# A change to a kernel

A Trainium2 kernel in raw Bass. Each change is traced through the code before it is run; then its result is given, and at the end why.

## The inputs

From the reference program:

~~~python
kernel_name = 'mk_gps_d1_gnn_r8_a39a78'
~~~

The reference program's inputs, by name, type and shape:

~~~text
x: float32 [6250, 256]
src: int32 [100000]
dst: int32 [100000]
L0_gnn_W: float32 [256, 256]
L0_gnn_conv_bias: float32 [256]
L0_gnn_ln_weight: float32 [256]
L0_gnn_ln_bias: float32 [256]
L0_gnn_prelu_a: float32 [1]
L0_mix_t: float32 [4]
L0_mix_w_qkv: float32 [256, 384]
L0_mix_mem_kv: float32 [2, 4, 32, 4]
L0_mix_w_out: float32 [128, 256]
L0_mix_b_out: float32 [256]
L0_mix_g_out: float32 [256]
L0_mix_g_pre: float32 [256]
L0_ffn_gamma: float32 [256]
L0_ffn_beta: float32 [256]
L0_ffn_Wr: float32 [256, 8]
L0_ffn_br: float32 [8]
L0_ffn_W1: float32 [8, 256, 512]
L0_ffn_b1: float32 [8, 512]
L0_ffn_W2: float32 [8, 512, 256]
L0_ffn_b2: float32 [8, 256]
~~~

## The kernel

This version passes the check below. Parts that the changes do not touch are left out, as marked.

~~~python
import concourse.bass as bass
from concourse import mybir
from contextlib import ExitStack
f32, i32, bf16, f16 = mybir.dt.float32, mybir.dt.int32, mybir.dt.bfloat16, mybir.dt.float16
i16 = mybir.dt.int16
ALU, ACT, AX = mybir.AluOpType, mybir.ActivationFunctionType, mybir.AxisListType
P = 128
N, E, D = 6250, 100000, 256
NX, HID, EPS = 8, 512, 1e-5
HEADS, DH, MEM = 4, 32, 4
KC = D // P
HC = HID // P
T = -(-N // P)
TAIL = N - (T - 1) * P
NP = T * P
GC = 4
GE = GC * P
NG = -(-E // GE)
GH = NG // 2
WIN = 96
NC = NG * GC
OHC = 14
AHC = 28
OHB = NC // AHC
# ... lines 25 to 34 stand in the diff
RUNS = [(min(g0 for (g0, _), k in zip(DBLK, DWB) if k == d), max(g1 for (_, g1), k in zip(DBLK, DWB) if k == d), d)
        for d in sorted(set(DWB))]
assert all((d - 1) * -(-WIN // d) < WIN for d in DWB) and list(DWB) == sorted(DWB) and T * DW <= 512
GQ = NG - ND
FIRST = (1 - GQ) % 4
ZR = 6
WC = 2
NWC = -(-T // WC)
ACCW = N + P
assert ACCW >= (N // WIN + 1) * WIN and ND < GH and NG == 2 * GH and NG == 4 * T and NC % (2 * OHC) == 0 and T % 4 == 1
PADNODE = 8191
SW = -(-N // WIN)
NTILE = (2 * N + NX * (P - 1)) // P
NSTEP = NTILE + 1
assert (NTILE - 1) % 4 == 0
IB = 7
NB = 7
assert 2 * T == 2 * NB * IB
UN = 4
U = T // UN
W1ROW = KC * HID + HC
PIECE = 250
NPIECE = N // PIECE
SPAN = 2 * PIECE
NSPAN = -(-N // SPAN)
assert NPIECE * PIECE == N
SLAB = 4 * P
NSLAB = -(-T // 4)
NPAIR = -(-T // 2)
def build(nc, a_x, a_src, a_dst, a_gw, a_cb, a_lnw, a_lnb, a_pre, a_wqkv, a_mk, a_mv, a_wout, a_bout,
          a_gout, a_gpre, a_gamma, a_beta, a_wr, a_br, a_w1, a_w2, a_b2, a_out):
    table = nc.dram_tensor("table", (N, D), f32, kind="Internal").ap()
    outside = nc.dram_tensor("outside", (P, NC), f32, kind="Internal").ap()
    ntable = nc.dram_tensor("ntable", (N, D + 2), f32, kind="Internal").ap()
    dflat = nc.dram_tensor("dflat", (NP,), f32, kind="Internal").ap()
    with ExitStack() as ctx:
        def sb(name, shape, dt=f32):
            return ctx.enter_context(nc.sbuf_tensor(name, shape, dt))
        def semaphore(phase, name):
            phase.append(nc.alloc_semaphore(name))
            return phase[-1]
        def over(phase):
            nc.clear_and_free_semaphores(phase)
            nc.all_engine_barrier()
        R1 = sb("R1", [P, T * D])
        R2 = sb("R2", [P, KC * NP])
        R3 = sb("R3", [P, KC * ACCW])
        RG = sb("RG", [P, 4 * W1ROW])
        x_all = R1[:, 0:T * D].rearrange("p (t f) -> p t f", f=D)
# ... lines 84 to 90 stand in the diff
            lo = (t - t % 2) * P
            return halved(zT[:, t % 2, lo:lo + D])
        def halved(ap):
            return ap.rearrange("p (k n) -> p k n", k=KC)
        acc = R3[:, :].rearrange("p (k n) -> p k n", k=KC)
        grows = RG[:, 0:16 * D].rearrange("p (s f) -> p s f", f=D)
        dstrel = sb("dstrel", [P, NG + 1, GC])
        dslow = R1[:, T * P:T * P + NC].rearrange("p (g c) -> p g c", c=GC)
        dall = R1[:, 0:N]
        gw = RG[:, 4 * D:6 * D].rearrange("p (k n) -> p k n", k=KC)
        fstats = RG[:, 6 * D:6 * D + KC * NPIECE * 6].rearrange("p (k i s) -> p k i s", k=KC, s=6)
        stats = RG[:, 9 * D:9 * D + 6 * T].rearrange("p (t s) -> p t s", s=6)
        mv = RG[:, 9 * D + 6 * T:9 * D + 8 * T].rearrange("p (t s) -> p t s", s=2)
        srci = sb("srci", [P, NG, GC], i32)
        base_i = sb("base_i", [1, NG], i32)
        off_i = sb("off_i", [1, GC, GH], i32)
        first_i = sb("first_i", [1, GH], i32)
        slo = sb("slo", [P, MD])
        iokey = sb("iokey", [P, T * DW], f16)
        ohk = sb("ohk", [P, 2, T * DW], bf16)
        ohs = sb("ohs", [P, 3, P], bf16)
        zrow = sb("zrow", [P, ZR, D])
        vsl = sb("vsl", [P, 2, P + 1])
        flag_i = sb("flag_i", [1, 1], i32)
        ident = sb("ident", [P, P])
        ones = sb("ones", [P, P])
        tri = sb("tri", [P, P])
        iwin = sb("iwin", [P, P])
        valid = sb("valid", [P, 1])
        wqkv = sb("wqkv", [P, KC, 384])
        gpre = sb("gpre", [P, KC])
        gamma = sb("gamma", [P, KC])
        beta = sb("beta", [P, KC])
        wr = sb("wr", [P, KC, NX])
        wout = sb("wout", [P, D])
        cw = wout
        bout = sb("bout", [P, D])
        gout = sb("gout", [P, D])
        pre = sb("pre", [P, 1])
        cbf, lnwf, lnbf = (RG[:, 16 * D + KC * k:16 * D + KC * (k + 1)] for k in range(3))
        brr = sb("brr", [P, NX])
        mk = sb("mk", [P, MEM])
        mvv = sb("mvv", [P, MEM])
        deg = sb("deg", [P, T])
        dinv = sb("dinv", [P, T])
        rstd = sb("rstd", [P, T])
        zs_s = sb("zs_s", [P, T])
        zs_b = sb("zs_b", [P, T])
        cq = sb("cq", [P, T])
        x1s = sb("x1s", [P, T])
        x1b = sb("x1b", [P, T])
        ssq = sb("ssq", [P, T])
        sa = sb("sa", [P, T])
        sc = sb("sc", [P, T])
        sd = sb("sd", [P, T])
        slot = sb("slot", [P, 4, D])
        slotb = sb("slotb", [P, 2, D])
        ksl = sb("ksl", [P, 2, P])
        esl = sb("esl", [P, 2, P])
        qsl = esl
        qtl = vsl[:, :, 0:P]
        small = sb("small", [P, 64])
        S_t = sb("S_t", [P, 2, GC, WIN])
        idxb = small[:, 56:60].bitcast(i32)
        ps = [ctx.enter_context(nc.psum_tensor(f"ps{i}", [P, 512], f32)) for i in range(8)]
        def window(k):
            return ps[k][:, 0:KC * WIN].rearrange("p (h w) -> p h w", h=KC)
        class Chain:
            def __init__(self, eng, s, start=0):
                self.eng, self.s, self.n = eng, s, start
            def done(self, ins):
                self.n = self.n + 1
                ins.then_inc(self.s, 1)
                self.eng.wait_ge(self.s, self.n)
        zflat = zrow[:, :, :].rearrange("p s f -> p (s f)")
        sflat = slot[:, :, :].rearrange("p s f -> p (s f)")
        dst_ld = zflat[:, 0:1024].bitcast(i32).rearrange("p (h e) -> p h e", h=2)
        dstf = zflat[:, 0:1024].rearrange("p (h e) -> p h e", h=2)
        src_ld = R3[:, 0:1024].bitcast(i32).rearrange("p (h e) -> p h e", h=2)
        srcf = R3[:, 0:1024].rearrange("p (h e) -> p h e", h=2)
        ends = R3[:, 1024:1024 + NC].bitcast(i32)
        hiI = R3[:, 2000:2000 + NC].bitcast(i32)
        loI = R3[:, 3000:3000 + NC].bitcast(i32)
        hiB = R3[:, 4000:4000 + NC // 2].bitcast(bf16)
        loB = R3[:, 4500:4500 + NC // 2].bitcast(bf16)
        relf = R3[:, 11600:12624].rearrange("p (h e) -> p h e", h=2)
        tmpf = sflat[:, 0:1024].rearrange("p (h e) -> p h e", h=2)
        dT = RG[:, 2048:2048 + NC].rearrange("p (g c) -> p g c", c=GC)
        slowT = RG[:, 2848:2848 + NC].rearrange("p (g c) -> p g c", c=GC)
        iox = RG[:, 0:P * AHC // 2].bitcast(bf16).rearrange("p (j c) -> p j c", c=AHC)
        ohlo = [R2[:, 2500 * k:2500 * k + P * AHC // 2].bitcast(bf16).rearrange("p (j c) -> p j c", c=AHC)
                for k in range(OHR)]
        ohhi = [R2[:, 2500 * k + 1800:2500 * k + 1800 + T * AHC // 2].bitcast(bf16).rearrange("p (j c) -> p j c", c=AHC)
                for k in range(OHR)]
        zeroB = slotb[:, 0, 0:P // 2].bitcast(bf16)
# ... lines 186 to 192 stand in the diff
        iokey_i = S_t[:, :, :, :].rearrange("p s c w -> p (s c w)").bitcast(i32)[:, 0:T * DW]
        FULL = GH * GE
        TWICE = 2 * FULL - E
        assert 0 <= TWICE < GE
        ZD, ZA = 3, 2
        ZG = ZD + ZA
        NZG = -(-(T - 1) // ZG)
        def dve_tiles(g):
            return [t for t in range(g * ZG, min(g * ZG + ZG, T)) if t % ZG < ZD]
        def act_tiles(g):
            return [t for t in range(g * ZG, min(g * ZG + ZG, T)) if t % ZG >= ZD]
        def made(tiles, t):
            return sum(len(tiles(g)) for g in range(t // ZG)) + len([u for u in tiles(t // ZG) if u <= t])
        def pair(p):
            return range(2 * p, min(2 * p + 2, T))
        EARLY = 2
        BY_DVE = 17
        later = []
        got = [semaphore(later, f"a_rows{k}") for k in range(16)]
        phase = []
        with nc.Block(no_gpsimd_drain=True) as block:
            pads = semaphore(phase, "p_pads")
            w_end = semaphore(phase, "p_edge_ends_in")
            d_in = semaphore(phase, "p_dst_in")
            e_in = semaphore(phase, "p_src_in")
            x_in = [semaphore(phase, f"p_x_in{k}") for k in range(7)]
            w_in = semaphore(phase, "p_weights_in")
            iw_ok = semaphore(phase, "p_iota")
            id_ok = semaphore(phase, "p_identity")
            blk_in = semaphore(phase, "p_block_masks")
            twice = semaphore(phase, "p_doubles_padded")
            dv = semaphore(phase, "p_dve_order")
            pl = semaphore(phase, "p_pool_order")
            iox_ok = semaphore(phase, "p_wide_iota")
            hi_ok = semaphore(phase, "p_tile_numbers")
            hb_ok = semaphore(phase, "p_tile_numbers_short")
            cast_ok = semaphore(phase, "p_edges_cast")
            tr_ok = semaphore(phase, "p_transposed")
            tr_ev = semaphore(phase, "p_transposed_copied")
            rt_ok = semaphore(phase, "p_offsets_transposed")
            rel_ev = semaphore(phase, "p_offsets_copied")
            least_ok = semaphore(phase, "p_chunk_least")
            first_ok = semaphore(phase, "p_block_first")
            rel_ok = semaphore(phase, "p_offsets_ready")
            col_ok = semaphore(phase, "p_bases_ready")
            bt_ok = semaphore(phase, "p_base_transposed")
            oh_ok = semaphore(phase, "p_onehots_ready")
            oh_free = semaphore(phase, "p_onehots_free")
            deg_ok = semaphore(phase, "p_deg_ready")
            slow_ok = semaphore(phase, "p_outside_ready")
            slow_out = semaphore(phase, "p_outside_stored")
            sum_ok = semaphore(phase, "p_sums")
            p_in = semaphore(phase, "p_product_in")
            p_root = semaphore(phase, "p_product_root")
            aff_ok = semaphore(phase, "p_affine_ready")
            val_ok = semaphore(phase, "p_values_ready")
            root_ok = semaphore(phase, "p_roots_ready")
            inv_ok = semaphore(phase, "p_inverse_roots")
            zd_ok = semaphore(phase, "p_z_by_vector")
            za_ok = semaphore(phase, "p_z_by_scalar")
            tw = semaphore(phase, "p_table_written")
            zt_ps = semaphore(phase, "p_zT_psum")
            zt_ok = semaphore(phase, "p_zT_copied")
            @block.sync
            def _(sp):
                sp.dma_start(ends[:, 0:ECOL], a_dst[0:P * ECOL].rearrange("(p e) -> p e", e=ECOL)).then_inc(w_end, 16)
                sp.wait_ge(pads, 1)
                sp.dma_start(ends[0:E - P * ECOL, ECOL:ECOL + 1],
                             a_dst[P * ECOL:E].rearrange("(p e) -> p e", e=1)).then_inc(w_end, 16)
                for src_, dst_, sem_ in ((a_dst, dst_ld, d_in), (a_src, src_ld, e_in)):
                    for h, at in enumerate((0, E - FULL)):
                        sp.dma_start(dst_[0:GH, h, :], src_[at:at + FULL].rearrange("(p e) -> p e", e=GE)).then_inc(sem_, 16)
                for k in range(7):
                    lo, hi = 7 * k, min(7 * k + 7, T - 1)
                    sp.dma_start(x_all[:, lo:hi, :],
                                 a_x[lo * P:hi * P, :].rearrange("(t p) f -> p t f", p=P)).then_inc(x_in[k], 16)
                sp.wait_ge(pads, 2)
                sp.dma_start(x_all[0:TAIL, T - 1, :], a_x[(T - 1) * P:N, :]).then_inc(x_in[6], 16)
                for d_, s_ in (
                    (wqkv[:, :, :], a_wqkv.rearrange("(k p) n -> p k n", p=P)),
# ... lines 273 to 364 left out
            def _(pool):
# ... lines 366 to 382 left out
                for a, b in DBLK:
# ... lines 384 to 423 left out
            def _(pe):
# ... lines 425 to 478 left out
                for k in range(4):
                    nc.tensor.transpose(ps[6][0:1, k * GH:(k + 1) * GH], cols[0:GH, k:k + 1], ident[0:GH, 0:GH])
                for k in range(GC + 1):
                    last = nc.tensor.transpose(ps[7][0:1, k * GH:(k + 1) * GH], cols[0:GH, 4 + k:5 + k],
# ... lines 483 to 487 left out
            def _(v):
# ... lines 489 to 535 left out
                ch.done(nc.vector.tensor_scalar(val3[:, 2 * T:3 * T], ps[7][:, 0:T], 1.0, None, ALU.add))
                v.sem_inc(val_ok, 1)
                v.wait_ge(p_root, 1)
                ch.done(nc.vector.reciprocal(inv, inv))
                ch.done(nc.vector.tensor_tensor(fix, inv, inv, ALU.mult))
                ch.done(nc.vector.tensor_tensor(fix, fix, prod, ALU.mult))
                ch.done(nc.vector.tensor_scalar(fix, fix, -0.5, 1.5, ALU.mult, ALU.add))
                ch.done(nc.vector.tensor_tensor(inv, inv, fix, ALU.mult))
                ch.done(nc.vector.tensor_tensor(zs_b[:, :], negmean, zs_s[:, :], ALU.mult))
                v.sem_inc(aff_ok, 1)
                for g in range(NZG):
                    for t in dve_tiles(g):
                        nc.vector.tensor_scalar(x_all[:, t, :], x_all[:, t, :], zs_s[:, t:t + 1], zs_b[:, t:t + 1],
                                                ALU.mult, ALU.add).then_inc(zd_ok, 1)
                v.wait_ge(root_ok, 1)
                ch.done(nc.vector.reciprocal(root3, root3))
                v.sem_inc(inv_ok, 1)
                v.wait_ge(first_ok, 1)
                ch.done(nc.vector.tensor_copy(cols[h, 8:9], ps[6][0:GH, 500:501]))
                ch.done(nc.vector.tensor_reduce(cols[h, 0:2], dstf[h, :, :], AX.X, ALU.min))
                ch.done(nc.vector.tensor_scalar(cols[h, 4:8], least[h, :], cols[h, 8:9], None, ALU.subtract))
                ch.done(nc.vector.tensor_scalar(bad[h, :], cols[h, 4:8], 0.0, None, ALU.is_lt))
                ch.done(nc.vector.tensor_scalar(cut[h, :], cols[h, 4:8], float(DLIM), None, ALU.is_gt))
                ch.done(nc.vector.tensor_tensor(bad[h, :], bad[h, :], cut[h, :], ALU.add))
                ch.done(nc.vector.scalar_tensor_tensor(cut[h, :], bad[h, :], -1e5, least[h, :], ALU.mult, ALU.add))
                ch.done(nc.vector.tensor_scalar(cut[h, :], cut[h, :], cols[h, 0:1], isd[h, 0:1], ALU.subtract,
                                                ALU.mult))
                ch.done(nc.vector.tensor_scalar(cut[h, :], cut[h, :], cols[h, 0:1], None, ALU.add))
                nc.vector.tensor_scalar(relf[h, 1, :], dstf[h, 1, :], cols[h, 1:2], None, ALU.subtract)
                for c in range(GC):
                    last = nc.vector.tensor_scalar(relf[h, 0, c * P:(c + 1) * P], dstf[h, 0, c * P:(c + 1) * P],
                                                   cut[h, c:c + 1], None, ALU.subtract)
                ch.done(last)
                v.sem_inc(rel_ok, 1)
                ch.done(nc.vector.tensor_scalar(tmpf[h, :, :], dstf[h, :, :], float(N), None, ALU.is_lt))
                ch.done(nc.vector.tensor_tensor(tmpf[h, :, :], tmpf[h, :, :], relf[h, :, :], ALU.mult))
                ch.done(nc.vector.tensor_reduce(cols[h, 2:4], tmpf[h, :, :], AX.X, ALU.max))
                ch.done(nc.vector.tensor_tensor(cols[h, 2:3], cols[h, 2:3], isd[h, 1:2], ALU.mult))
                v.sem_inc(col_ok, 1)
                v.wait_ge(rel_ev, 2)
                v.wait_ge(tr_ev, 4)
                for g0, g1, d in RUNS:
                    nc.vector.tensor_scalar(slowT[:, g0:g1, :], dstrel[:, g0:g1, :], float(d), -1e6, ALU.is_lt, ALU.mult)
                ch.done(nc.vector.tensor_scalar(slowT[:, ND:NG, :], dstrel[:, ND:NG, :], float(WIN), -1e6, ALU.is_lt,
                                                ALU.mult))
                ch.done(nc.vector.tensor_tensor(slowT, slowT, dT, ALU.add))
                v.sem_inc(slow_ok, 1)
                v.wait_ge(bt_ok, 1)
                ch.done(nc.vector.tensor_copy(base_i[0:1, :], ps[6][0:1, 0:NG]))
                ch.done(nc.vector.tensor_scalar(off_i[0:1, :, :].rearrange("p c g -> p (c g)"), ps[7][0:1, 0:GC * GH], 0.0,
                                                float(DLIM), ALU.max, ALU.min))
                ch.done(nc.vector.tensor_copy(first_i[0:1, :], ps[7][0:1, GC * GH:(GC + 1) * GH]))
                ch.done(nc.vector.tensor_reduce(small[0:1, 0:1], ps[6][0:1, NG:2 * NG], AX.X, ALU.max))
                ch.done(nc.vector.tensor_scalar(flag_i[0:1, :], small[0:1, 0:1], float(WIN), None, ALU.is_ge))
                for p in range(BY_DVE):
                    lo, hi = 2 * p * P, (2 * p + 2) * P
                    v.wait_ge(zt_ok, p + 1)
                    nc.vector.tensor_copy(acc[:, :, lo:hi], zT[:, :, lo:hi])
        over(phase)
        rs = cq
        negM = small[:, 1:2]
        mrow = slotb[:, 0, 0:P]
        emk = small[:, 4:4 + MEM]
        emT = sb("emT", [MEM, P])
        mvT = sb("mvT", [MEM, P + 1])
        cn = slotb[:, 0, P:2 * P]
        cnT = slotb[:, 1, 0:P]
        key = dstrel[:, 0:ND, :].rearrange("p g c -> p (g c)")
        zero16 = slotb[:, 1, P:2 * P].bitcast(bf16)
        spare = slot[:, 2:4, :].rearrange("p s f -> p (s f)")
        hotk = [ohk[:, 0, :], ohk[:, 1, :], spare[:, 0:222].bitcast(bf16)[:, 0:T * DW],
                spare[:, 222:444].bitcast(bf16)[:, 0:T * DW]]
        hots = [ohs[:, 0, :], ohs[:, 1, :], ohs[:, 2, :], spare[:, 444:444 + P // 2].bitcast(bf16)]
        xring = [slot[:, 0, :], slot[:, 1, :], slotb[:, 0, :]]
        XR = len(xring)
        junk = slotb[:, 1, 0:P].bitcast(bf16)
        psK = [ps[2], ps[3]]
        psD = ps[4]
        psA = [ps[5][:, 0:D], ps[6][:, 0:D]]
        psQ, psT, psO = ps[5][:, 0:P], ps[6][:, 0:P], ps[7][:, 0:D]
# ... lines 616 to 625 stand in the diff
            return range(n * (q - lo) // (hi - lo), n * (q - lo + 1) // (hi - lo))
        def quarter(seq, r):
            seq = list(seq)
            return seq[(len(seq) * r + 2) // 4:(len(seq) * (r + 1) + 2) // 4]
        def chunks(q):
            for (g0, g1), lo, hi in zip(DBLK, BUILT, BUILT[1:]):
                for m in share(q, lo, hi, (g1 - g0) * GC):
                    yield g0 * GC + m
        def products(q):
            for b in range(NDB):
                for j in share(q, USED[b], USED[b + 1], T):
                    yield b, j
        def block_rows(b):
            return adj[b % 2][:, T - KC:T, :]
        def block_of(m):
            return next(b for b, (g0, g1) in enumerate(DBLK) if m < g1 * GC)
        phase = later
        with nc.Block(no_gpsimd_drain=True) as block:
            pe_done = semaphore(phase, "a_group_multiplied")
            s_ok = semaphore(phase, "a_onehots")
            acc_ok = semaphore(phase, "a_group_added")
            key_ok = semaphore(phase, "a_chunk_onehots")
            cnt_ps = semaphore(phase, "a_chunk_counted")
            cnt_ok = semaphore(phase, "a_chunk_added")
            clear = semaphore(phase, "a_counts_cleared")
            z_in = [semaphore(phase, f"a_z_rows{k}") for k in range(ZR)]
            z_used = semaphore(phase, "a_z_rows_used")
            blk_cp = semaphore(phase, "a_block_rows_copied")
            blk_t = semaphore(phase, "a_block_turned")
            blk_ok = semaphore(phase, "a_block_added")
            k_ps = semaphore(phase, "a_keys_psum")
            k_max = semaphore(phase, "a_keys_max")
            kv_ps = semaphore(phase, "a_kv_psum")
            v_ok = semaphore(phase, "a_values_copied")
            ks_ok = semaphore(phase, "a_keys_less_max")
            ex_ok = semaphore(phase, "a_keys_exp")
            cx_ok = semaphore(phase, "a_context_added")
            m_ok = semaphore(phase, "a_max_ready")
            mem_ok = semaphore(phase, "a_memory_exp")
            mid_pe = semaphore(phase, "a_setup_products")
            mid_dve = semaphore(phase, "a_setup_vector")
            q_ps = semaphore(phase, "a_q_psum")
            q_top = semaphore(phase, "a_q_max")
            q_sub = semaphore(phase, "a_q_less_max")
            q_exp = semaphore(phase, "a_q_exp")
            q_sum = semaphore(phase, "a_q_sum")
            q_inv = semaphore(phase, "a_q_sum_inverse")
            q_n = semaphore(phase, "a_q_normed")
            qt_ps = semaphore(phase, "a_qT_psum")
            qt_ok = semaphore(phase, "a_qT_copied")
            o_ps = semaphore(phase, "a_o_psum")
            o_ok = semaphore(phase, "a_o_ready")
            sq_ok = semaphore(phase, "a_o_squared")
            xs_in = [semaphore(phase, f"a_x{k}") for k in range(XR)]
            xb_ok = semaphore(phase, "a_x_plus_norm")
            on_ok = semaphore(phase, "a_attention_normed")
            res_ok = semaphore(phase, "a_residual_summed")
            root_in = semaphore(phase, "a_root_in")
            root_ok = semaphore(phase, "a_root_done")
            dv = semaphore(phase, "a_dve_order")
            late = semaphore(phase, "a_late_weights_in")
            dr_ok = semaphore(phase, "a_dinv_rows_copied")
            dr_out = semaphore(phase, "a_dinv_rows_stored")
            da_in = semaphore(phase, "a_dinv_spread")
            @block.sync
            def _(sp):
                def z_rows(b, j):
                    i = b * T + j
                    if i >= ZR:
                        sp.wait_ge(z_used, i - ZR + 1)
                    n = P if j < T - 1 else TAIL
                    sp.dma_start(zrow[0:n, i % ZR, :], table[j * P:j * P + n, :]).then_inc(z_in[i % ZR], 16)
                def x_tile(t):
                    if t >= XR:
                        sp.wait_ge(res_ok, t - XR + 1)
                    if t < T - 1:
                        sp.dma_start(xring[t % XR], a_x[t * P:(t + 1) * P, :]).then_inc(xs_in[t % XR], 16)
                    else:
                        sp.dma_start(xring[t % XR][0:TAIL, :], a_x[t * P:N, :]).then_inc(xs_in[t % XR], 16)
                for q in range(-2, GQ - 2):
                    for b, j in products(q + 2):
                        z_rows(b, j)
                    for t in share(q + 2, D0, D1, T):
                        x_tile(t)
                    if q == B1 + 6:
# ... lines 711 to 713 left out
                sp.wait_ge(blk_t, NDB - 1)
                sp.dma_start(dall, dflat[0:N].unsqueeze(0).to_broadcast([P, N])).then_inc(da_in, 16)
                sp.wait_ge(pe_done, GQ - 2)
# ... lines 717 to 723 left out
            def _(pool):
                for q in range(EARLY, GQ):
# ... lines 726 to 734 left out
            def _(pe):
# ... lines 736 to 748 left out
                def count(m):
# ... lines 750 to 752 left out
                    wide = T * DWB[block_of(m)]
                    nc.tensor.matmul(psK[m % 2][:, 0:wide], hots[m % 4], hotk[m % 4][:, 0:wide], start=True,
                                     stop=True).then_inc(cnt_ps, 1)
                def product(b, j):
                    i = b * T + j
                    pe.wait_ge(z_in[i % ZR], i // ZR * 16 + 16)
                    if j == 0:
                        pe.wait_ge(cnt_ok, DBLK[b][1] * GC)
# ... lines 761 to 763 left out
                    nc.tensor.matmul(psD[:, 0:D], adj[b % 2][0:n, j, :], zrow[0:n, i % ZR, :], start=j == 0,
# ... lines 765 to 807 left out
                def attention(q, r):
# ... lines 809 to 835 left out
                    if q == B1 + 1 and r == 0:
                        pe.wait_ge(qt_ok, T)
                        nc.tensor.transpose(psT[0:T, :], dinv[:, :], ident[:, :]).then_inc(mid_pe, 1)
                    for s in quarter(share(q, B0, B1, T + 3), r):
# ... lines 840 to 845 left out
                for q in range(GQ):
                    if q in USED[1:]:
                        turn_block(USED.index(q) - 1)
# ... lines 849 to 857 left out
            def _(act):
                def wipe(b, j, n):
                    return act.activation(adj[b % 2][:, j:j + n, :], iwin[:, :].unsqueeze(1).to_broadcast([P, n, P]),
# ... lines 861 to 895 left out
                for q in range(GQ):
                    if q in USED[1:] and USED.index(q) - 1 < NDB - 2:
                        b = USED.index(q) - 1
# ... lines 899 to 901 left out
                    for r in range(4):
                        for b, j in quarter(products(q), r):
                            if b < NDB - 2 and j % WC == WC - 1 and j < T - 2:
# ... lines 905 to 914 left out
                        for s in quarter(share(q, B0, B1, T + 3), r):
# ... lines 916 to 921 left out
                        if q == B1 and r == 0:
# ... lines 923 to 925 left out
                        for t in quarter(share(q, D0, D1, T), r):
                            x_plus_norm(t)
            @block.vector
            def _(v):
# ... lines 930 to 945 left out
                def add_block(b, groups):
                    at = nc.vector.value_load(first_i[0:1, DBLK[b][0]:DBLK[b][0] + 1], min_val=0, max_val=N - 1)
# ... lines 948 to 951 left out
                def chunk_onehots(m):
                    if m >= 4:
                        v.wait_ge(cnt_ps, m - 3)
                    wide = T * DWB[block_of(m)]
# ... lines 956 to 958 left out
                def chunk_add(m):
# ... lines 960 to 964 left out
                    if m == DBLK[b][0] * GC:
                        v.wait_ge(clear, b + 1 if b < 2 else 2 + (b - 1) * NWC)
                    wide = DWB[b]
                    win = adj[b % 2][:, :, bass.ds(at, wide)]
# ... lines 969 to 988 left out
                def top(t):
                    return small[:, 8 + 4 * (t % 2):12 + 4 * (t % 2)]
                def tot(t):
                    return small[:, 16 + 4 * (t % 2):20 + 4 * (t % 2)]
# ... lines 993 to 1022 left out
                def attention(q, r):
                    for t in quarter(share(q, A0, A1, T), r):
                        keys_max(t)
                    if q == A1 and r == 2:
# ... lines 1027 to 1029 left out
                        ch.done(nc.vector.tensor_reduce(small[:, 0:1], psC[:, 0:P], AX.X, ALU.max))
                        ch.done(nc.vector.tensor_reduce(small[:, 2:3], mk[:, :], AX.X, ALU.max))
                        ch.done(nc.vector.tensor_tensor(small[:, 0:1], small[:, 0:1], small[:, 2:3], ALU.max))
                        ch.done(nc.vector.tensor_scalar(negM, small[:, 0:1], -1.0, None, ALU.mult))
                        v.sem_inc(m_ok, 1)
                        ch.done(nc.vector.tensor_scalar(cn, ident[:, :], small[:, 0:1], None, ALU.mult))
# ... lines 1036 to 1046 left out
                    if q == C1 and r == 2:
                        v.wait_ge(cx_ok, T)
                        ch.done(nc.vector.reciprocal(small[:, 3:4], psC[:, P:P + 1]))
                        ch.done(nc.vector.tensor_scalar(cn, psC[:, 0:P], small[:, 3:4], float(DH) ** -0.5, ALU.mult,
# ... lines 1051 to 1067 left out
                    for s in quarter(share(q, B0, B1, T + 3), r):
# ... lines 1069 to 1080 left out
                    if q == B1 and r == 0:
# ... lines 1082 to 1084 left out
                    if q == B1 + 1 and r == 0:
# ... lines 1086 to 1092 left out
                    if q == B1 + 1 and r == 2:
                        v.wait_ge(mid_pe, 6)
                        nc.vector.tensor_copy(ksl[0:T, 0, :], psT[0:T, :]).then_inc(dr_ok, 1)
                    for t in quarter(share(q, D0, D1, T), r):
# ... lines 1097 to 1099 left out
                    if q == GQ - 1 and r == 3:
# ... lines 1101 to 1126 left out
                for q in range(GQ):
                    if q in USED[1:]:
                        add_block(blocks, q - 1)
                        blocks += 1
                    for r in range(4):
# ... lines 1132 to 1138 left out
                        if r == 2 and q + 1 < GQ:
                            onehots(q + 1)
                add(GQ - 1, blocks)
        over(phase)
        phase = []
        with nc.Block(no_gpsimd_drain=True) as block:
# ... lines 1145 to 1152 left out
            dcur = small[:, 16:16 + GC]
# ... lines 1154 to 1216 left out
        aw, bw = small[:, 20:22], small[:, 22:24]
        tot2, side = small[:, 24:26], small[:, 26:27]
# ... lines 1219 to 1221 left out
        c0 = small[:, 40:40 + NX]
# ... lines 1223 to 1262 left out
        w1_sb = R1[:, 0:NX * W1ROW].rearrange("p (e f) -> p e f", e=NX)
# ... lines 1264 to 1272 left out
        with nc.Block(no_gpsimd_drain=True) as block:
# ... lines 1274 to 1448 left out
            def _(act):
                act.activation(iox16, iwin[:, :].unsqueeze(2).to_broadcast([P, P, OHC]), ACT.Copy).then_inc(ready, 1)
                act.wait_ge(root_in, 1)
                act.activation(small[:, 30:31], small[:, 31:32], ACT.Sqrt).then_inc(root_ok, 1)
# ... lines 1453 to 1503 left out
            def _(v):
# ... lines 1505 to 1535 left out
                both = small[:, 32:32 + 2 * KC].rearrange("p (k s) -> p k s", s=2)
# ... lines 1537 to 1545 left out
                mu, d1, d2, off = small[:, 36:37], small[:, 37:38], small[:, 38:39], small[:, 50:52]
# ... lines 1547 to 1552 left out
                val, root = small[:, 31:32], small[:, 30:31]
# ... lines 1554 to 1915 left out
~~~

## The check

Each version is built for the chip and then run in the instruction-level simulator with its race detector on. The run must end, and the outputs must be finite and agree with the reference within bounds. A version can fail by a data race, a semaphore race, a deadlock, NaN or inf, wrong values, a read of memory that it has not written, or a refusal by the build. The simulator fills memory that was never written with NaN and refuses most reads of bytes that still belong to an earlier tile.

## Change 1, to the kernel above

~~~diff
--- before.py
+++ after.py
@@ -25,10 +25,10 @@
 OHR = 4
 ECOL = E // P
 assert OHB % OHR == 0 and ECOL < NC and E - ECOL * P <= P
-DBLK = ((0, 27), (27, 38), (38, 46), (46, 53), (53, 59), (59, 65), (65, 70), (70, 75))
+DBLK = ((0, 27), (27, 38), (38, 46), (46, 53), (53, 59), (59, 65), (65, 70), (70, 75), (75, 79))
 ND = DBLK[-1][1]
 NDB = len(DBLK)
-DWB = (5, 5, 6, 7, 8, 8, 8, 9)
+DWB = (5, 5, 6, 7, 8, 8, 8, 9, 9)
 DW = max(DWB)
 DLIM = P - DW
 MD = ND * GC
@@ -84,7 +84,7 @@
         zT = R2[:, :].rearrange("p (k n) -> p k n", k=KC)
         y_all = x_all
         o_all = x_all
-        adj = [R1[:, b * T * P:(b + 1) * T * P].rearrange("p (j n) -> p j n", n=P) for b in range(2)]
+        adj = [R1[:, (b + NDB) % 2 * T * P:((b + NDB) % 2 + 1) * T * P].rearrange("p (j n) -> p j n", n=P) for b in range(2)]
         def o_tile(t):
             if t == T - 1 and T % 2 == 1:
                 return zT[:, :, t * P:T * P]
@@ -186,7 +186,7 @@
         root3, val3, tmp3 = (RG[:, 3660 + 3 * T * k:3660 + 3 * T * (k + 1)] for k in range(3))
         negmean, total_x = sd[:, :], sa[:, :]
         iwin_i = slotb[:, 1, 0:P].bitcast(i32)
-        cols = sb("cols", [P, 16])
+        cols = small[:, 8:17]
         least, cut, bad = (sb(name, [P, GC]) for name in ("least", "cut", "bad"))
         inblk = S_t[:, :, :, :].rearrange("p s c w -> p (s c w)")[:, 500:500 + P]
         isd = sb("isd", [P, 2])
@@ -616,10 +616,10 @@
         psC = ps[7]
         A0, A1 = 0, 12
         C0, C1 = 14, 34
-        B0, B1 = 37, 88
-        D0, D1 = 91, GQ - 2
-        BUILT = (0, 33, 47, 61, 74, 86, 95, 104, 112)
-        USED = (33, 47, 61, 74, 86, 95, 104, 112, GQ - 2)
+        B0, B1 = 37, 86
+        D0, D1 = 89, GQ - 2
+        BUILT = (0, 29, 41, 53, 64, 74, 84, 93, 101, 108)
+        USED = (29, 41, 53, 64, 74, 84, 93, 101, 108, GQ - 2)
         def share(q, lo, hi, n):
             if not lo <= q < hi:
                 return range(0)
~~~

### Trace

1. The diff, hunk by hunk.
 - DBLK gains (75, 79) and DWB gains a 9. ND goes 75→79, NDB 8→9, MD 300→316, GQ 121→117. `DW` stays 9 and `DLIM` 119.
 - `adj` picks its half of R1 by `(b + NDB) % 2`.
 - `cols` becomes `small[:, 8:17]` in place of its own [P, 16] tensor.
 - B1, D0/D1, BUILT and USED get new step numbers. These move work between steps on the queues; they name no new buffer or bank.

2. Constants and asserts. T = 49, NG = 196, GH = 98, NC = 784.
 - `ND < GH`: 79 < 98. `T * DW` = 441 ≤ 512.
 - `(d - 1) * -(-WIN // d) < WIN` for d = 9 gives 8·11 = 88 < 96. DWB is still sorted.
 - RUNS for d = 9 becomes (70, 79), and `slowT[:, ND:NG, :]` starts at 79, so the two abut without a gap.
 - FIRST: (1−121)%4 = 0 and (1−117)%4 = 0. GQ falls by 4, so any ring taken modulo 2 or 4 from the end keeps its phase.
 
 The build asserts hold.

3. Space. `slo = sb("slo", [P, MD])` grows by 16 fp32, 64 bytes per partition. The removed `cols` was 16 fp32, also 64 bytes. `iokey` and `ohk` depend on DW, which is unchanged. The net is 0 bytes.

4. Are nine columns enough for `cols`? The printed uses lie within `cols[h, 0:2]`, `cols[h, 2:4]`, `cols[h, 4:8]` and `cols[h, 8:9]`. PE reads `cols[0:GH, k:k + 1]` for k = 0..3 and `cols[0:GH, 4 + k:5 + k]` for k = 0..4, so the top index is 8, the ninth column, which is small column 16. Each column is written on rows 0:GH before `v.sem_inc(col_ok, 1)`. No printed line reaches column 9, and the slice ends at exactly the right width.

5. Does another use of `small` meet columns 8..16 in the first block? Vector writes `small[0:1, 0:1]` for the flag, which is column 0. `idxb` is columns 56:60. In the second block `top(t)` covers 8..15 and `tot(t)` covers 16..23, and those do overlap `cols`. Between them stands `over(phase)`, with `nc.all_engine_barrier()`. PE's last read of `cols` feeds ps[7], and vector waits `v.wait_ge(bt_ok, 1)` before evacuating it, so the reads finish inside block one. No value of `cols` is read later on a printed line. The alias closes at the barrier.

6. Which half of R1 does each block use? With NDB = 9, adj[0] is half (0+9)%2 = 1, columns 6272..12543. adj[1] is half (1+9)%2 = 0, columns 0..6271. Block 0 uses half 1, block 1 half 0, block 7 half 0, block 8 half 1. Under the old numbers block 6 was in half 0 and block 7 in half 1. The last block is therefore in half 1 both times.

7. Why does that matter? `dall = R1[:, 0:N]` is columns 0..6249, inside half 0. The load runs after `sp.wait_ge(blk_t, NDB - 1)`, which is now 8. Can the broadcast land while half 0 is still used? Eight turned blocks are 0..7, and block 7 is the last tenant of half 0. Block 8 is built and multiplied in half 1. Wipes are gated by `b < NDB - 2`, so b ≤ 6. Block 7 is not wiped after its products, while block 6's wipe prepares half 1 for block 8. Without the parity term, block 8 would have sat under `dall`; the second hunk is what keeps them apart. `dslow`, columns 6272..7055, lies in half 1, which holds the last block before and after; its load line is left out.

8. The schedule tables. BUILT has 10 entries for 9 blocks. Its intervals are 0–29, 29–41, 41–53, 53–64, 64–74, 74–84, 84–93, 93–101 and 101–108. USED has 10, from 29 to GQ−2 = 115, and `USED[b + 1]` for b = 8 is that 115. USED[b] equals BUILT[b+1] throughout.
 - First: 27·4 = 108 chunks over 29 steps is 3 or 4 a step. The last is m = 107 in step 28, and PE's `pe.wait_ge(cnt_ok, DBLK[b][1] * GC)` wants 108 at step 29.
 - Middle: block 4 has 24 chunks over 10 steps.
 - Last: block 8 has 16 chunks over 7 steps, ending at m = 315. The wait is 79·4 = 316.

9. Does building block b collide with reads of block b−2 in the same half? Block b starts building at BUILT[b] = USED[b−1], where the products of b−2 end. In code, vector also waits `clear` for `2 + (b - 1) * NWC`, with NWC = 25: block 2 wants 27 and block 8 wants 177. Wiping comes from blocks 0..6, seven batches; 2 + 7·25 = 177 if each batch is NWC increments. The wipe bodies are partly left out, but the formula and the gate both scale with b and NDB.

10. Could the z-row ring stall? Block 8 multiplies 49 tiles over steps 108..114, 7 a step, and the SP loop issues two steps ahead, held by `sp.wait_ge(z_used, i - ZR + 1)`. SP blocks at that point, and PE needs only rows with smaller i already issued. Interleaved `x_tile(t)` waits on `res_ok` for t−2. D's window is 89..114, 26 steps for 49 tiles, at most two a step. Tile t waits for residual t−3, which needs products only from earlier or equal steps, whose rows SP has issued by program order. No cycle appears on the printed lines.

11. Attention order. B covers 37..85: 52 items over 49 steps, so three steps carry two, placed by `quarter` at r = 0 and r = 2. At q = 86 the stream is empty; the dinv transpose comes at q = 87 (`qt_ok` ≥ 49), its copy at q = 87, r = 2, and D starts at 89. SP's extra store is at 92. All four distances from B1 are kept. `xring` reuses slotb[:, 0], where `cn` sat around step 34. SP reaches D0's tiles only through z_used counts from about step 87.

12. The end of the loop. USED[1:] are nine steps up to 115 < 117, so `turn_block` runs for 0..8 and `add_block` nine times. Edges that miss a window still take the `slowT` route, so the new block's width of 9 decides which path they take.

13. Weighing. No fault follows from any step. The riskiest new access is block 8 in R1 beside the `dall` load, closed by `(b + NDB) % 2` together with `sp.wait_ge(blk_t, NDB - 1)`. Next is `cols` inside `small`, closed by the barrier. The doubt left lies in omitted wipe and step lines. The forecast is that the version passes.

Verdict before the run: it passes the check (chance of passing: 83 in 100).

### Result

The version passed the check. It also gave the right result on a Trainium2 chip.

## Why change 1 passed

A near version failed with a data race:

~~~text
RaceCondition: Single-core race (core 0)
WRITE(R1) without proper synchronization with prior op READ(R1) which is PE instruction #3047, but this WRITE is only synchronized with PE instructions through #3046. The current op is SDMA packets on HWDGE queue of SP (qSPDynamicHW) engines 0,1,2,3,4,5,6,7,8,9,10,11,12,13,14,15 (#529 on engine 0).
Prior Instruction I-8142 :  PE Matmult wait:S[a_z_rows3]>=1168 out=[dt.float32@ps4_set:[[512, 128], [1, 256]]] in=[dt.float32@zrow_set+768:[[1536, 128], [1, 256]], dt.float32@R1_set+5504:[[12544, 128], [1, 128]]] start_tensor_calc=False stop_tensor_calc=False tile_size=(128, 128) tile_position=(0, 0)  update:S[a_z_rows_used]++1
[cut]
~~~

From that version to this one:

~~~diff
--- before.py
+++ after.py
@@ -85,5 +85,5 @@
         y_all = x_all
         o_all = x_all
-        adj = [R1[:, b * T * P:(b + 1) * T * P].rearrange("p (j n) -> p j n", n=P) for b in range(2)]
+        adj = [R1[:, (b + NDB) % 2 * T * P:((b + NDB) % 2 + 1) * T * P].rearrange("p (j n) -> p j n", n=P) for b in range(2)]
         def o_tile(t):
             if t == T - 1 and T % 2 == 1:
~~~

The danger is the last block sharing columns with `dall = R1[:, 0:N]`, columns 0..6249. SP loads it after `sp.wait_ge(blk_t, NDB - 1)`, now 8, which orders blocks 0..7 and not block 8. With NDB = 9, `(b + NDB) % 2` puts `adj[0]`, and so block 8, in columns 6272..12543. Block 7, the last tenant of columns 0..6271, is turned before the load.

The near version lacks that term, so block 8 sits in columns 0..6271. Its message names a matmul reading R1+5504 (5504 / 128 = tile 43) with `a_z_rows3` at 1168. Since 1168 / 16 = 73, i = 72·6 + 3 = 435 = 8·49 + 43, which is block 8, tile 43. The write is an SP DMA into R1; it is likely the `dall` load, because `dslow` starts at 6272.

The limit #3046 fits too: the last row load, i = 440, waits for `z_used` of 435, so matmuls 0..434 are ordered and 435 is the first that is not. The kernel before the change had eight blocks, so block 7 was in the upper half and the plain parity sufficed. The rule comes from the code and the message; the Trainium skill likewise asks for a wait between engines that share memory.

The trace in hindsight. Step 7 decided it: block 8 would otherwise lie under `dall`, and the near version's message names exactly a block 8 read. Steps 6 and 8 supply the halves and the block numbers, and they recount correctly. Step 9 rested on the wipe bodies, which are left out, and step 7 on the unprinted `dslow` load and the unprinted increments of `blk_t`; the pass settles the wipe bodies and the increments of `blk_t` for the simulator. The space net of 0 and the nine columns of `cols` in steps 3 to 5 also held. The correct result on the chip is a separate observation.

To carry over. When the number of blocks that alternate between two buffers changes parity, check which buffer the last block lands in, and whether a load into the other buffer waits for every block that used it.
